# A change to a kernel

A Trainium2 kernel in raw Bass. Each change is traced through the code before it is run; then its result is given, and at the end why.

## The inputs

The reference program's inputs, by name, type and shape:

~~~text
x: float32 [2, 1024, 256]
ctx_768: float32 [2, 64, 192]
mask_BxS2_bk0: bool [2, 64]
L0_xattn_ln_x_g: float32 [192]
L0_xattn_ln_x_b: float32 [192]
L0_xattn_ln_l_g: float32 [256]
L0_xattn_ln_l_b: float32 [256]
L0_xattn_qn_g: float32 [64]
L0_xattn_kn_g: float32 [64]
L0_xattn_Wq: float32 [256, 256]
L0_xattn_Wkv: float32 [512, 192]
L0_xattn_Wlkv: float32 [512, 256]
L0_xattn_Wo: float32 [256, 256]
L0_xattn_bo: float32 [256]
L0_ffn_gate_w: float32 [8, 256]
L0_ffn_expert_gate: float32 [8, 704, 256]
L0_ffn_expert_up: float32 [8, 704, 256]
L0_ffn_expert_down: float32 [8, 256, 704]
L0_ffn_shared_gate: float32 [704, 256]
L0_ffn_shared_up: float32 [704, 256]
L0_ffn_shared_down: float32 [256, 704]
L1_xattn_Wq: float32 [256, 256]
L1_xattn_Wk: float32 [256, 192]
L1_xattn_Wv: float32 [256, 192]
L1_xattn_Wo: float32 [256, 256]
L1_xattn_bo: float32 [256]
L1_ffn_Wg: float32 [256, 8]
L1_ffn_W1: float32 [8, 256, 1024]
L1_ffn_b1: float32 [8, 1024]
L1_ffn_W2: float32 [8, 1024, 256]
L1_ffn_b2: float32 [8, 256]
~~~

## The kernel

This version passes the check below. Parts that the changes do not touch are left out, as marked.

~~~python
from contextlib import ExitStack
import numpy as np
import concourse.bass as bass
from concourse import mybir
ALU = mybir.AluOpType
ACT = mybir.ActivationFunctionType
AX = mybir.AxisListType
F32 = mybir.dt.float32
F32R = mybir.dt.float32r
BF16 = mybir.dt.bfloat16
I32 = mybir.dt.int32
U32 = mybir.dt.uint32
U8 = mybir.dt.uint8
ds = bass.ds
P = 128
B = 2
S = 1024
T = B * S
TILES = T // P
GT = 4
GROUPS = TILES // GT
GPB = GROUPS // B
D = 256
KC = D // P
C = 64
# ... lines 26 to 28 left out
H = 4
HD = 64
# ... lines 31 to 66 left out
    uses, before = {}, [0, 0]
# ... lines 68 to 75 left out
    for n, use in enumerate(order):
# ... lines 77 to 80 left out
def build(nc, ap, out):
    ctx = ExitStack()
    with ctx:
        def sb(name, shape, dt=F32, scope=ctx):
            return scope.enter_context(nc.sbuf_tensor(name, shape, dt))
        def sem(name):
            return ctx.enter_context(nc.semaphore(name))
        psum = ctx.enter_context(nc.psum_tensor("psum", [P, 8, 512], F32))
        x = sb("x", [P, TILES, D])
        xn = sb("xn", [P, TILES, D])
        ident = sb("ident", [P, P])
# ... lines 92 to 189 left out
        both = sb("both", [P, TILES, E], F32, moe)
# ... lines 191 to 196 left out
        before = sb("before", [P, P], F32, moe)
# ... lines 198 to 200 left out
        at1 = ExitStack()
        a_raw = sb("a_raw", [P, 2, KC, D], F32, at1)
        a_h = sb("a_h", [P, 2, KC, D], F32R, at1)
        a_l = sb("a_l", [P, 2, KC, D], F32R, at1)
        c_raw = sb("c_raw", [PX, 2, KX, D], F32, at1)
        c_h = sb("c_h", [PX, 2, KX, D], F32R, at1)
        c_l = sb("c_l", [PX, 2, KX, D], F32R, at1)
        bo1 = sb("bo1", [P, D], F32, at1)
        xc1 = sb("xc1", [P, DC], F32, at1)
        cT_h = sb("cT_h", [PX, KX, P], F32R, at1)
        cT_l = sb("cT_l", [PX, KX, P], F32R, at1)
        cd_h = sb("cd_h", [PX, KX, B, 2, C], F32R, at1)
        cd_l = sb("cd_l", [PX, KX, B, 2, C], F32R, at1)
        kb_h = sb("kb_h", [P, B, KC, H * C], F32R, at1)
# ... lines 215 to 222 stand in the diff
        q1_h = sb("q1_h", [P, KC, GT * P], F32R, at1)
        q1_l = sb("q1_l", [P, KC, GT * P], F32R, at1)
        p1 = sb("p1", [P, GT, H * C], F32, at1)
        m1 = sb("m1", [P, GT, H], F32, at1)
        d1 = sb("d1", [P, GT, H], F32, at1)
        p1T_h = sb("p1T_h", [P, KC, GT * P], F32R, at1)
        p1T_l = sb("p1T_l", [P, KC, GT * P], F32R, at1)
        o1_h = sb("o1_h", [P, KC, GT * P], F32R, at1)
        o1_l = sb("o1_l", [P, KC, GT * P], F32R, at1)
        at1.close()
# ... lines 233 to 251 left out
        pair = sb("pair", [P, 3, E], I32, cho)
# ... lines 253 to 283 left out
        ye1 = sb("ye1", [P, CT, D], F32, wrk)
        wrk.close()
        ff1.close()
        rows1 = nc.dram_tensor("token_rows", [T, XG], F32, kind="Internal").ap()
        rows = nc.dram_tensor("expert_rows", [(ROUTED + TILES) * P, D], F32, kind="Internal").ap()
        results = nc.dram_tensor("expert_results", [(ROUTED + TILES) * P, D], F32, kind="Internal").ap()
        names = """x_in consts w_in ident cst stat_s aggr_s veps rstd_s xn_s xt_s tp lnf_s lnh_s lnl_s
            qkv_s raw_s sq_s ss_s rms0 rms_s nrm_s ng_s hi_s lo_s vh_s vl_s t12 ev_a ev_d wsp_h
# ... lines 292 to 298 stand in the diff
        s = {n: sem(n) for n in names}
        block = ctx.enter_context(nc.Block())
        x_tiled = ap["x"].rearrange("(t p) d -> p t d", p=P)
        out_tiled = out.rearrange("(t p) d -> p t d", p=P)
        def projected(engine, b):
            engine.wait_ge(s["vl_s"], (b + 1) * (GPB * GT))
            engine.wait_ge(s["ev_a"], 1 + (b + 1) * (GPB * 6))
            engine.wait_ge(s["ev_d"], 1 + (b + 1) * (GPB * 6))
# ... lines 307 to 312 stand in the diff
            engine.sem_inc(s["met"], 1)
        @block.sync
        def _(sp):
            for name in COUNT_FROM_ONE:
                sp.sem_inc(s[name], 1)
            for g in range(GROUPS):
                sp.dma_start(x[:, g * GT:(g + 1) * GT, :], x_tiled[:, g * GT:(g + 1) * GT, :]).then_inc(s["x_in"], 16)
# ... lines 320 to 331 left out
            for part in (rows[0:ROUTED * P], results[0:ROUTED * P]):
                sp.dma_start(part.rearrange("(n p) d -> p n d", p=P),
                             zeros[:].unsqueeze(1).broadcast_to((P, ROUTED, D))).then_inc(s["zeroed"], 16)
# ... lines 335 to 337 left out
            def load_block(m):
                sp.wait_ge(s["tx"], 1 + m)
                sp.dma_start(xb[:], rows[ds(m * P, P), :]).then_inc(s["xbi"], 16)
# ... lines 341 to 344 left out
            with sp.Fori(0, total) as m:
                load_block(m + 1)
            blocks_done(sp)
            sp.dma_start(xc1[:], ap["ctx"]).then_inc(s["a1_in"], 16)
            sp.dma_start(c_raw[:], ap["wkv1"]).then_inc(s["a1_in"], 16)
            sp.dma_start(a_raw[:], ap["wqo1"]).then_inc(s["a1_in"], 16)
            sp.dma_start(bo1[:], ap["bo1"].partition_broadcast(P)).then_inc(s["a1_in"], 16)
            sp.wait_ge(s["x1a"], 1 + TILES)
# ... lines 353 to 357 left out
            sp.wait_ge(s["xn_s"], 4 * TILES)
            sp.dma_start(rows1_tiled[:, :, 0:D], xn[:]).then_inc(s["row1"], 16)
# ... lines 360 to 362 left out
            with sp.Fori(1, E) as w:
                sp.wait_ge(s["vs_ls"], w * CUTS)
                sp.dma_start(v_raw[:], ap["experts1"][ds(w, 1)].rearrange("o p c -> p (o c)")).then_inc(s["v_in"], 16)
        @block.gpsimd
        def _(pool):
            pool.memset(zeros[:], 0.0).then_inc(s["zero_s"], 1)
            pool.memset(ident[:], 0.0).then_inc(s["ident"], 1)
            pool.memset(neg_half[:], -0.5).then_inc(s["cst"], 1)
            pool.wait_ge(s["ident"], 1)
            pool.affine_select(out=ident[:], in_=ident[:], compare_op=ALU.not_equal, fill=1.0, base=0,
                               pattern=[[-1, P]], channel_multiplier=1).then_inc(s["ident"], 1)
# ... lines 374 to 379 left out
            pool.tensor_scalar(qk_gain[:, 0:D], qk_gain[:, 0:D], HD ** -0.5, None, ALU.mult).then_inc(s["cst"], 1)
            pool.wait_ge(s["cst"], 6)
            pool.tensor_tensor(qk_gain[:, D:], qk_gain[:, D:], qk_gain[:, 0:D], ALU.mult).then_inc(s["cst"], 1)
            pool.wait_ge(s["cst"], 7)
            pool.wait_ge(s["c_dve"], 2)
            pool.tensor_scalar(crs[:], cmv[:, 1:2], LN_EPS, None, ALU.add).then_inc(s["c_pool"], 1)
            pool.wait_ge(s["c_pool"], 1)
            pool.tensor_tensor(crs[:], crs[:], neg_half[:, 0:1], ALU.pow).then_inc(s["c_pool"], 1)
            def inverse_group(n, g, slope, shift):
                r = rstd[:, g * GT:(g + 1) * GT]
                pool.wait_ge(s["aggr_s"], n * TILES + (g + 1) * GT)
                pool.tensor_scalar(r, mean_var[:, g * GT:(g + 1) * GT, 1], slope, shift, ALU.mult, ALU.add).then_inc(s["veps"], 1)
                pool.wait_ge(s["veps"], n * GROUPS + g + 1)
# ... lines 393 to 398 left out
            pool.tensor_tensor(wqkv_l[:], wqkv[:], wqkv_h[:].bitcast(F32), ALU.subtract).then_inc(s["wsp_l"], 1)
            pool.tensor_tensor(wo_l[:], wo[:], wo_h[:].bitcast(F32), ALU.subtract).then_inc(s["wsp_l"], 1)
            pool.wait_ge(s["c_dve"], 6)
            pool.tensor_scalar(cms[:], cms[:], 1.0 / HD, RMS_EPS ** 2, ALU.mult, ALU.max).then_inc(s["c_pool"], 1)
            pool.wait_ge(s["c_pool"], 3)
            pool.tensor_tensor(cms[:], cms[:], neg_half[:, 0:H], ALU.pow).then_inc(s["c_pool"], 1)
            with pool.Fori(0, B) as b:
                with pool.Fori(0, GPB) as gg:
                    g = b * GPB + gg
                    for t in range(GT):
                        pool.wait_ge(s["lnh_s"], g * GT + t + 1)
                        pool.tensor_tensor(lnl[:, t], lnf[:, t], lnh[:, t].bitcast(F32), ALU.subtract).then_inc(s["lnl_s"], 1)
                    def reciprocal_rms(t):
                        pool.wait_ge(s["ss_s"], g * GT + t + 1)
                        pool.sem_inc(s["met"], 1)
                        pool.tensor_scalar(rms[:, t, :], ssq[:, t, :], 1.0 / HD, RMS_EPS ** 2, ALU.mult, ALU.max).then_inc(s["rms0"], 1)
# ... lines 415 to 417 left out
                    for t in range(GT):
# ... lines 419 to 421 left out
                        pool.tensor_tensor(qkv[:, t, D:2 * D], qkv[:, t, D:2 * D], qk_gain[:, D:], ALU.mult).then_inc(s["ng_s"], 1)
# ... lines 423 to 426 left out
                with pool.Fori(0, GPB) as gg:
                    g = b * GPB + gg
                    for t in range(GT):
                        xg = x[:, ds(g * GT + t, 1), :]
# ... lines 431 to 493 left out
                pool.tensor_tensor(x[:, t, :], x[:, t, :], bo1[:], ALU.add).then_inc(s["x1b"], 1)
# ... lines 495 to 545 left out
        def _(act):
            def copy(o, i, name, n=1):
                act.activation(o, i, ACT.Copy).then_inc(s[name], n)
# ... lines 549 to 642 left out
            def gate_logits(layer, gw_raw, gw_h, xT_h, slots, logitT, logit):
                def logits_out(g):
                    act.wait_ge(s["lg_s"], layer * GROUPS + g + 1)
# ... lines 646 to 648 left out
                for t in range(TILES):
# ... lines 650 to 652 left out
                    if t >= slots:
                        act.wait_ge(s["lg_s"], layer * GROUPS + (t - slots) // GT + 1)
# ... lines 655 to 665 left out
            act.activation(logit[:], logit[:], ACT.Exp).then_inc(s["rt_e"], 1)
# ... lines 667 to 681 left out
            def store_result(m):
                act.wait_ge(s["yo"], m + (SHARED + 1))
                act.wait_ge(s["yst"], 1 + m * 16)
                copy(y_sb[:], psum[:, 7, 0:D], "ye")
                act.wait_ge(s["ye"], m + (SHARED + 2))
                act.dma_start(results[ds(m * P, P), :], y_sb[:]).then_inc(s["yst"], 16)
# ... lines 688 to 699 left out
            def routed_expert(w, side):
# ... lines 701 to 706 left out
                if one:
                    act.wait_ge(s["yo"], SHARED)
# ... lines 709 to 715 left out
                with act.Fori(0, more) as i:
# ... lines 717 to 722 left out
            with act.Fori(0, E // 2 - 1) as p:
# ... lines 724 to 727 left out
            act.wait_ge(s["a1_in"], 64)
            copy(c_h[:], c_raw[:], "a1_h")
            copy(a_h[:], a_raw[:], "a1_h")
            act.wait_ge(s["c1_pe"], 1)
            copy(cT_h[:], psum[0:PX, 0, 0:KX * P].rearrange("p (k c) -> p k c", k=KX), "c1_act")
            act.wait_ge(s["c1_dve"], 1)
            for k in range(KX):
                for src, dst in ((cT_h, cd_h), (cT_l, cd_l)):
                    act.wait_ge(s["c1_act"], 1)
                    copy(dst[:, k], src[:, k, :].bitcast(F32).rearrange("p (b c) -> p b c", b=B).unsqueeze(2)
                         .broadcast_to((PX, B, 2, C)), "c1_act")
            act.wait_ge(s["c1_pe"], 3)
            act.wait_ge(s["zk"], 2)
            for k in range(KC):
                for hh in range(2):
                    half = slice(hh * C, (hh + 1) * C)
                    head = 2 * k + hh
                    copy(kb_h[half, :, k, head * C:(head + 1) * C],
                         psum[half, 1, k * P:(k + 1) * P].rearrange("p (b c) -> p b c", b=B), "c1_act")
                    copy(vb_h[half, :, k, hh * HD:(hh + 1) * HD],
# ... lines 748 to 776 stand in the diff
            def rows_high(n):
                for t in range(CT):
                    act.wait_ge(s["xe_t"], n * CT + t + 1)
                    copy(xe_h[:, :, t * P:(t + 1) * P], psum[:, 6 + t % 2, 0:D].rearrange("p (k c) -> p k c", k=KC), "xe_hs")
            def weights_high(w, side):
                act.wait_ge(s["v_in"], 16 * (w + 1))
                for c in range(CUTS):
                    cols = slice(c * CUT, (c + 1) * CUT)
                    copy(v_h[side][:, cols], v_raw[:, cols], "vs_hs")
                    yield
            def expert1(e, side, last):
# ... lines 788 to 790 left out
                for f in range(FT1):
# ... lines 792 to 794 left out
                    act.activation(gl[:, f % 2, :], psum[:, f % 2, :], ACT.Gelu, bias=b1[:, ds(e * FT1 + f, 1)]).then_inc(s["gl_s"], 1)
# ... lines 796 to 803 left out
            with act.Fori(0, E // 2 - 1) as p:
# ... lines 805 to 809 left out
        def _(dve):
# ... lines 811 to 816 left out
            def normalized(n, g, src):
                dve.wait_ge(s["rstd_s"], n * GROUPS + g + 1)
                for t in range(g * GT, (g + 1) * GT):
                    dve.tensor_scalar(xn[:, t, :], src[:, t, :], mean_var[:, t, 0:1], rstd[:, t:t + 1],
                                      ALU.subtract, ALU.mult).then_inc(s["xn_s"], 1)
# ... lines 822 to 834 left out
            def low_gate(layer, gw_raw, gw_h, gw_l):
                dve.wait_ge(s["gw_hs"], layer + 1)
                dve.tensor_tensor(gw_l[:], gw_raw[:], gw_h[:].bitcast(F32), ALU.subtract).then_inc(s["gw_ls"], 1)
            def low_tile(layer, t, xT_h, xT_l, slots):
                cols = slice((t % slots) * P, (t % slots + 1) * P)
                dve.wait_ge(s["gx_h"], layer * TILES + t + 1)
                dve.tensor_tensor(xT_l[:, :, cols], psum[:, t % 4, 0:D].rearrange("p (k c) -> p k c", k=KC),
                                  xT_h[:, :, cols].bitcast(F32), ALU.subtract).then_inc(s["gx_l"], 1)
# ... lines 843 to 846 left out
            dve.wait_ge(s["x_in"], 16 * GROUPS)
# ... lines 848 to 850 left out
            dve.tensor_scalar(xcn[:], xc[:], cmv[:, 0:1], crs[:], ALU.subtract, ALU.mult).then_inc(s["c_dve"], 1)
            statistics(0, 2, x)
            dve.wait_ge(s["c_pe"], 1)
            for k in range(KX):
                dve.tensor_scalar(cf[:, k, :], psum[0:PX, 0, k * P:(k + 1) * P], lnx_g[:, k:k + 1], lnx_b[:, k:k + 1],
                                  ALU.mult, ALU.add).then_inc(s["c_dve"], 1)
# ... lines 857 to 861 left out
            for b in range(B):
                dve.tensor_scalar(mask_rows[0:1, b, PIECE - P + b * C:PIECE - P + (b + 1) * C], mask_f[:, b * C:(b + 1) * C], 1.0, BIG,
                                  ALU.subtract, ALU.mult).then_inc(s["mask_s"], 1)
            dve.tensor_tensor(cl[:], cf[:], ch[:].bitcast(F32), ALU.subtract).then_inc(s["mask_s"], 1)
            dve.wait_ge(s["wsp_h"], 1)
            dve.tensor_tensor(wkvx_l[:], wkvx[:], wkvx_h[:].bitcast(F32), ALU.subtract).then_inc(s["mask_s"], 1)
# ... lines 868 to 870 left out
            dve.tensor_reduce(cms[:], csq[:].rearrange("p (h d) -> p h d", h=H), AX.X, ALU.add).then_inc(s["c_dve"], 1)
            dve.wait_ge(s["c_pool"], 4)
            ck = ckv[:, 0:D].rearrange("p (h d) -> p h d", h=H)
            dve.tensor_tensor(ck, ck, cms[:].unsqueeze(2).broadcast_to((P, H, HD)), ALU.mult).then_inc(s["c_dve"], 1)
            dve.wait_ge(s["c_dve"], 7)
            dve.tensor_tensor(ckv[:, 0:D], ckv[:, 0:D], qk_gain[:, D:], ALU.mult).then_inc(s["c_dve"], 1)
            dve.wait_ge(s["c_act"], 4)
            dve.tensor_tensor(v[:, KT - 1, :, HD:], ckv[:, D:].rearrange("p (h d) -> p h d", h=H),
                              v[:, KT - 1, :, 0:HD].bitcast(F32), ALU.subtract).then_inc(s["c_dve"], 1)
            dve.wait_ge(s["c_act"], 5)
            khead = ck.unsqueeze(2).broadcast_to((P, H, 2, HD))
            dve.tensor_tensor(cparts[:, H:, :].rearrange("p h (r d) -> p h r d", r=2), khead,
                              cparts[:, 0:H, :].rearrange("p h (r d) -> p h r d", r=2).bitcast(F32),
                              ALU.subtract).then_inc(s["c_dve"], 1)
# ... lines 885 to 887 left out
            with dve.Fori(0, B) as b:
# ... lines 889 to 938 left out
                with dve.Fori(0, GPB) as gg:
# ... lines 940 to 981 left out
                    for t in range(GT):
# ... lines 983 to 986 left out
                        xg = x[:, ds(g * GT + t, 1), :]
# ... lines 988 to 1056 left out
            dve.tensor_scalar(table[:, 1, 1:E + 1], blocks[:], -1.0, None, ALU.add).then_inc(s["tbl"], 1)
            dve.tensor_scalar(table[:, 2, 1:E + 2], first_block[:], -1.0, None, ALU.add).then_inc(s["tbl"], 1)
# ... lines 1059 to 1065 left out
            def x_low_shared(n):
                dve.wait_ge(s["xh_s"], n + 1)
                dve.tensor_copy(xbT_l[:], xT_l[:, :, ds(n * P, P)].bitcast(F32)).then_inc(s["xl_s"], 1)
            def x_low(n):
                dve.wait_ge(s["xh_s"], n + 1)
                dve.tensor_tensor(xbT_l[:], psum[:, 4, 0:D].rearrange("p (k c) -> p k c", k=KC), xbT_h[:].bitcast(F32),
                                  ALU.subtract).then_inc(s["xl_s"], 1)
            def hiddens(n):
                for c, (lo, hi) in enumerate(((0, FA), (FA, F))):
                    dve.wait_ge(s["si_s"], n * 2 + c + 1)
                    dve.wait_ge(s["gu"], n * 4 + 2 * c + 2)
                    dve.tensor_tensor(hid[:, lo:hi], psum[:, 2 * c + 1, 0:hi - lo], silu[:, lo:hi], ALU.mult).then_inc(s["h_s"], 1)
            def hidden_low(n):
                for c in range(2):
                    dve.wait_ge(s["hh_s"], n * 2 + c + 1)
                    dve.tensor_tensor(hT_l[:, 3 * c:3 * c + 3, :], psum[:, 5 + c, 0:3 * P].rearrange("p (k c) -> p k c", k=3),
                                      hT_h[:, 3 * c:3 * c + 3, :].bitcast(F32), ALU.subtract).then_inc(s["hl_s"], 1)
            def add_shared(n):
                dve.wait_ge(s["yo"], n + 1)
                xg = x[:, ds(n, 1), :]
                dve.tensor_tensor(xg[:, 0], psum[:, 7, 0:D], xg[:, 0], ALU.add).then_inc(s["ye"], 1)
# ... lines 1087 to 1112 left out
            dve.memset(kb_l[:].bitcast(F32), 0.0).then_inc(s["zk"], 1)
            dve.memset(vb_h[:].bitcast(F32), 0.0)
            dve.memset(vb_l[:].bitcast(F32), 0.0).then_inc(s["zk"], 1)
            def combine(g):
                for t in range(g * GT, (g + 1) * GT):
                    dve.wait_ge(s[f"got{t % 4}"], 32 * (t // 4 + 1))
                    for k in range(2):
                        last = dve.scalar_tensor_tensor(out=x[:, t, :], in0=y_got[:, 2 * (t % 4) + k, :], scalar=weight[k][:, t:t + 1],
                                                        in1=x[:, t, :], op0=ALU.mult, op1=ALU.add)
                        if k == 0:
                            step(last)
                    last.then_inc(s["out0"], 1)
                dve.wait_ge(s["out0"], (g + 1) * GT)
            combine(0)
            statistics(2, 0, x)
            dve.wait_ge(s["a1_h"], 2)
            dve.tensor_tensor(c_l[:], c_raw[:], c_h[:].bitcast(F32), ALU.subtract).then_inc(s["a1_l"], 1)
            dve.tensor_tensor(a_l[:], a_raw[:], a_h[:].bitcast(F32), ALU.subtract).then_inc(s["a1_l"], 1)
            dve.wait_ge(s["c1_act"], 1)
            dve.tensor_tensor(cT_l[:], psum[0:PX, 0, 0:KX * P].rearrange("p (k c) -> p k c", k=KX), cT_h[:].bitcast(F32),
                              ALU.subtract).then_inc(s["c1_dve"], 1)
# ... lines 1134 to 1139 left out
            dve.wait_ge(s["c1_act"], 5 + 4 * KC)
            dve.wait_ge(s["zk"], 2)
            for k in range(KC):
                for hh in range(2):
                    half = slice(hh * C, (hh + 1) * C)
                    head = 2 * k + hh
                    cols = slice(head * C, (head + 1) * C)
                    dve.tensor_tensor(kb_l[half, :, k, cols], psum[half, 1, k * P:(k + 1) * P].rearrange("p (b c) -> p b c", b=B),
                                      kb_h[half, :, k, cols].bitcast(F32), ALU.subtract).then_inc(s["c1_dve"], 1)
                    cols = slice(hh * HD, (hh + 1) * HD)
                    dve.tensor_tensor(vb_l[half, :, k, cols],
                                      psum[half, 2, :].rearrange("p (b d) -> p b d", b=B)[:, :, head * HD:(head + 1) * HD],
                                      vb_h[half, :, k, cols].bitcast(F32), ALU.subtract).then_inc(s["c1_dve"], 1)
            combine(3)
# ... lines 1154 to 1203 stand in the diff
            dve.wait_ge(s["k1c"], 7)
            r1 = [0]
            def step1(ins):
                ins.then_inc(s["r1"], 1)
                r1[0] += 1
                dve.wait_ge(s["r1"], r1[0])
            step1(dve.tensor_scalar(gates[:], gates[:], 1.0, None, ALU.add))
            step1(dve.reciprocal(gates[:], gates[:]))
            assert r1[0] == R1_GATES
            step1(dve.memset(known[:], 0.0))
            for j in range(3):
                step1(dve.memset(pair[:, j, :], (j + 1) << (BITS - 2)))
            with dve.Fori(0, ROUNDS) as i:
                dve.wait_ge(s["srch"], 1 + i)
                dve.wait_ge(s["shf"], 1 + i)
                dve.tensor_tensor(cand[:], known[:].bitcast(I32).unsqueeze(1).broadcast_to((P, 3, E)), pair[:],
                                  ALU.bitwise_or).then_inc(s["cnd"], 1)
                dve.wait_ge(s["cnd"], i + 1)
                dve.tensor_tensor(over[:], gates[:].unsqueeze(1).broadcast_to((P, 3, TILES, E)),
                                  cand[:].bitcast(F32).unsqueeze(2).broadcast_to((P, 3, TILES, E)),
                                  ALU.is_ge).then_inc(s["cmpd"], 1)
                dve.tensor_scalar(pair[:], pair[:], 2, None, ALU.logical_shift_right).then_inc(s["shf"], 1)
                dve.wait_ge(s["cnt"], i + 1)
                dve.tensor_reduce(tally3[:], psum[:, 7, 0:3 * P].rearrange("p (j t e) -> p j e t", j=3, e=E), AX.X,
                                  ALU.add).then_inc(s["round"], 1)
                dve.wait_ge(s["round"], i * 3 + 1)
                dve.scalar_tensor_tensor(out=trial[:], in0=tally3[:], scalar=float(CHOSEN), in1=cand[:].bitcast(F32),
                                         op0=ALU.is_ge, op1=ALU.mult).then_inc(s["round"], 1)
                dve.wait_ge(s["round"], i * 3 + 2)
                dve.tensor_reduce(best[:], trial[:].rearrange("p j e -> p e j"), AX.X, ALU.max).then_inc(s["round"], 1)
# ... lines 1234 to 1279 left out
            for t in range(TILES):
                if t >= 2:
                    dve.wait_ge(s["hot_pe"], t - 1)
                dve.tensor_tensor(hot[:, t % 2], columns[:].unsqueeze(1).broadcast_to((P, E, P)),
                                  row_f[:, t, :].unsqueeze(2).broadcast_to((P, E, P)), ALU.is_equal).then_inc(s["hots"], 1)
# ... lines 1285 to 1287 left out
            dve.scalar_tensor_tensor(out=tokens[:], in0=found[:, :, 0:CT], scalar=float(P), in1=found[:, :, CT:],
                                     op0=ALU.mult, op1=ALU.add).then_inc(s["found_s"], 1)
            def rows_low(n):
                for t in range(CT):
                    cols = slice(t * P, (t + 1) * P)
                    dve.wait_ge(s["xe_hs"], n * CT + t + 1)
                    dve.tensor_tensor(xe_l[:, :, cols], psum[:, 6 + t % 2, 0:D].rearrange("p (k c) -> p k c", k=KC),
                                      xe_h[:, :, cols].bitcast(F32), ALU.subtract).then_inc(s["xe_ls"], 1)
            def weights_low(w, side, c):
                cols = slice(c * CUT, (c + 1) * CUT)
                dve.wait_ge(s["vs_hs"], w * CUTS + c + 1)
                dve.tensor_tensor(v_l[side][:, cols], v_raw[:, cols], v_h[side][:, cols].bitcast(F32), ALU.subtract).then_inc(s["vs_ls"], 1)
            def expert1(e, side, last):
                dve.tensor_copy(gval[:, side, :], gathered[side][:, :, ds(D + e, 1)].rearrange("p t o -> p (t o)")).then_inc(s["gval_s"], 1)
                for f in range(FT1):
# ... lines 1303 to 1305 left out
                    dve.tensor_tensor(g_l[:, f, :], gl[:, f % 2, :], g_h[:, f, :].bitcast(F32), ALU.subtract).then_inc(s["gls"], 1)
# ... lines 1307 to 1329 left out
        def _(pe):
            def products(o, pairs):
                for n, (l, r) in enumerate(pairs):
                    last = pe.matmul(o, l, r, start=n == 0, stop=n == len(pairs) - 1)
                return last
# ... lines 1335 to 1453 left out
            def gate_logits(layer, xT_h, xT_l, slots, gw_h, gw_l, logitT):
# ... lines 1455 to 1469 left out
                for t in range(TILES):
                    transposed(t)
                    if t % GT == 1 and t > GT:
                        g = t // GT - 1
                        if g >= 2:
                            pe.wait_ge(s["lgt"], layer * GROUPS + g - 1)
                        logits(g)
                pe.wait_ge(s["lgt"], layer * GROUPS + GROUPS - 2)
                logits(GROUPS - 1)
                for t in range(TILES):
                    if t % GT == 0:
                        pe.wait_ge(s["lgt"], layer * GROUPS + t // GT + 1)
# ... lines 1482 to 1513 left out
            def down_products(n, side):
                wh, wl = w_h[side], w_l[side]
                pe.wait_ge(s["ye"], 1 + n)
                down = 2 * KC * F
                for c in range(2):
                    pe.wait_ge(s["hl_s"], n * 2 + c + 1)
# ... lines 1520 to 1523 left out
                last.then_inc(s["yo"], 1)
# ... lines 1525 to 1536 left out
            with pe.Fori(0, E // 2) as p:
                for side in (1, 0):
                    w = 2 * p + (1 if side else 2)
                    first = pe.value_load(table[0:1, 0, ds(w, 1)], min_val=0, max_val=ROUTED - LEAST)
                    more = pe.value_load(table[0:1, 1, ds(w, 1)], min_val=LEAST - 1, max_val=TILES - 1)
# ... lines 1542 to 1548 left out
                    with pe.Fori(0, more) as i:
# ... lines 1550 to 1556 left out
            pe.wait_ge(s["a1_in"], 64)
            for k in range(KX):
                last = pe.transpose(psum[0:PX, 0, k * P:(k + 1) * P], xc1[:, k * PX:(k + 1) * PX], ident[:])
            last.then_inc(s["c1_pe"], 1)
            pe.wait_ge(s["a1_l"], 2)
            pe.wait_ge(s["c1_dve"], 1)
            pe.wait_ge(s["c1_act"], 5)
            for k in range(KC):
                cols = slice(k * P, (k + 1) * P)
                last = products(psum[:, 1, cols], [(w[:, 0, c, cols], a[:, c, :]) for c in range(KX)
                                                   for w, a in ((c_h, cT_h), (c_h, cT_l), (c_l, cT_h))])
            last.then_inc(s["c1_pe"], 1)
            for b in range(B):
                last = products(psum[:, 2, b * D:(b + 1) * D],
                                [(a[:, c, b].rearrange("p r c -> p (r c)"), w[:, 1, c, :]) for c in range(KX)
                                 for w, a in ((c_h, cd_h), (c_h, cd_l), (c_l, cd_h))])
# ... lines 1573 to 1614 stand in the diff
                pe.wait_ge(s["cmpd"], i + 1)
                pe.matmul(psum[:, 7, 0:3 * P], ones_b[:], over[:].rearrange("p j t e -> p (j t e)"), start=True, stop=True).then_inc(s["cnt"], 1)
            pe.wait_ge(s["r1"], R1_FLAGS)
            pe.matmul(psum[:, 7, 0:P], ones1[:], above[:].rearrange("p t e -> p (t e)"), start=True, stop=True).then_inc(s["cnt"], 1)
            count_before(ties, before1, ones1)
            pe.wait_ge(s["r1"], R1_CHOSEN)
            count_before(chosen, before1, ones1)
            pe.wait_ge(s["hots"], 1)
# ... lines 1623 to 1628 left out
            def rows_transposed(n, side, t):
# ... lines 1630 to 1633 left out
                for k in range(KC):
                    last = pe.transpose(psum[:, 6 + t % 2, k * P:(k + 1) * P], gathered[side][:, t, k * P:(k + 1) * P], ident[:])
                last.then_inc(s["xe_t"], 1)
            def expert1(e, side, last_one):
# ... lines 1638 to 1640 left out
                for f in range(FT1):
                    if f >= 2:
                        pe.wait_ge(s["gl_s"], e * FT1 + f - 1)
                    cols = [slice(k * F1 + f * P, k * F1 + (f + 1) * P) for k in range(KC)]
                    products(psum[:, f % 2, :], [(w[:, cols[k]], a[:, k, :]) for k in range(KC)
# ... lines 1646 to 1712 left out
~~~

## The check

Each version is built for the chip and then run in the instruction-level simulator with its race detector on. The run must end, and the outputs must be finite and agree with the reference within bounds. A version can fail by a data race, a semaphore race, a deadlock, NaN or inf, wrong values, a read of memory that it has not written, or a refusal by the build. The simulator fills memory that was never written with NaN and refuses most reads of bytes that still belong to an earlier tile.

## Change 1, to the kernel above

~~~diff
--- before.py
+++ after.py
@@ -215,8 +215,6 @@
         kb_l = sb("kb_l", [P, B, KC, H * C], F32R, at1)
         vb_h = sb("vb_h", [P, B, KC, P], F32R, at1)
         vb_l = sb("vb_l", [P, B, KC, P], F32R, at1)
-        vs_h = sb("vs_h", [P, KC, P], F32R, at1)
-        vs_l = sb("vs_l", [P, KC, P], F32R, at1)
         xs1 = sb("xs1", [P, GT, D], F32, at1)
         x1_h = sb("x1_h", [P, KC, GT * P], F32R, at1)
         x1_l = sb("x1_l", [P, KC, GT * P], F32R, at1)
@@ -292,7 +290,7 @@
             wsp_l mask_s c_dve c_act c_pool c_pe qs_s sc_s mx_s exp_s rc_s pt_s ph_s ring0 ring1
             ol_s sr_s o_s oh_s y_s xb_s zero_s zeroed shared_in gw_in gw_hs gw_ls gx_h gx_l tp0 lgt
             lg_t lg_s lgc rt rt_e rt_pe tbl scat wr_in ws_h ws_l tx xbi xh_s xl_s gu si_s h_s th
-            hh_s hl_s yo ye yst got0 got1 got2 got3 out0 a1_in a1_h a1_l zk c1_pe c1_act c1_dve vsc
+            hh_s hl_s yo ye yst got0 got1 got2 got3 out0 a1_in a1_h a1_l zk c1_pe c1_act c1_dve
             xs1_s tp1 x1h x1l q1 q1h q1l sc1 mx1 sb1 e1 sm1 rc1 pn1 pt1 p1h p1l o1 o1h o1l y1 x1a
             x1b v_in vs_hs vs_ls b_in k1c r1 r1_e srch cmpd cnt met own hots hot_pe found_s round
             cnd shf best row1 ga0 ga1 xe_t xe_hs xe_ls h1 gl_s gh_s gls gval_s y1e yb1 ys1 sadd""".split()
@@ -307,6 +305,8 @@
         def attention_done(engine):
             for bank in range(2):
                 engine.wait_ge(s[f"ring{bank}"], 1 + GROUPS * RING[bank])
+        def x1_bank(t):
+            return psum[:, 6 + t // 2, t % 2 * D:(t % 2 + 1) * D].rearrange("p (k c) -> p k c", k=KC)
         def blocks_done(engine):
             total = engine.value_load(table[0:1, 0, E + 1:E + 2], min_val=1, max_val=ROUTED)
             engine.wait_ge(s["yst"], 1 + total * 16)
@@ -748,29 +748,37 @@
                          psum[half, 2, :].rearrange("p (b d) -> p b d", b=B)[:, :, head * HD:(head + 1) * HD], "c1_act")
             act.wait_ge(s["c1_dve"], 1 + 4 * KC)
             act.wait_ge(s["c1_act"], 5 + 4 * KC)
-            act.wait_ge(s["xn_s"], 3 * TILES)
-            with act.Fori(0, B) as b:
-                with act.Fori(0, GPB) as gg:
-                    g = b * GPB + gg
-                    copy(vs_h[:], vb_h[:, ds(b, 1)].rearrange("p o k d -> p (o k) d").bitcast(F32), "vsc")
-                    copy(vs_l[:], vb_l[:, ds(b, 1)].rearrange("p o k d -> p (o k) d").bitcast(F32), "vsc")
-                    for t in range(GT):
-                        copy(xs1[:, t, :], xn[:, ds(g * GT + t, 1), :].rearrange("p o d -> p (o d)"), "xs1_s")
-                    for t in range(GT):
-                        act.wait_ge(s["tp1"], g * GT + t + 1)
-                        copy(x1_h[:, :, t * P:(t + 1) * P], psum[:, t, 0:D].rearrange("p (k c) -> p k c", k=KC), "x1h")
-                    for k in range(KC):
-                        act.wait_ge(s["q1"], g * KC + k + 1)
-                        act.activation(q1_h[:, k, :], psum[:, 4 + k, :], ACT.Copy, scale=HD ** -0.5).then_inc(s["q1h"], 1)
-                    for t in range(GT):
-                        act.wait_ge(s["sb1"], g * GT + t + 1)
-                        act.activation(p1[:, t, :], p1[:, t, :], ACT.Exp).then_inc(s["e1"], 1)
-                    for t in range(GT):
-                        act.wait_ge(s["pt1"], g * GT + t + 1)
-                        copy(p1T_h[:, :, t * P:(t + 1) * P], psum[:, 4 + t, 0:D].rearrange("p (k c) -> p k c", k=KC), "p1h")
-                    for k in range(KC):
-                        act.wait_ge(s["o1"], g * KC + k + 1)
-                        copy(o1_h[:, k, :], psum[:, k, :], "o1h")
+            def group_copied(g):
+                act.wait_ge(s["xn_s"], 2 * TILES + (g + 1) * GT)
+                for t in range(GT):
+                    copy(xs1[:, t, :], xn[:, ds(g * GT + t, 1), :].rearrange("p o d -> p (o d)"), "xs1_s")
+            def queries1(g):
+                for t in range(GT):
+                    act.wait_ge(s["tp1"], g * GT + t + 1)
+                    copy(x1_h[:, :, t * P:(t + 1) * P], x1_bank(t), "x1h")
+                for k in range(KC):
+                    act.wait_ge(s["q1"], g * KC + k + 1)
+                    act.activation(q1_h[:, k, :], psum[:, 4 + k, :], ACT.Copy, scale=HD ** -0.5).then_inc(s["q1h"], 1)
+            def attention1(g, b, following):
+                if following:
+                    group_copied(g + 1)
+                for t in range(GT):
+                    act.wait_ge(s["sb1"], g * GT + t + 1)
+                    act.activation(p1[:, t, :], p1[:, t, :], ACT.Exp).then_inc(s["e1"], 1)
+                if following:
+                    queries1(g + 1)
+                for t in range(GT):
+                    act.wait_ge(s["pt1"], g * GT + t + 1)
+                    copy(p1T_h[:, :, t * P:(t + 1) * P], psum[:, t, D:2 * D].rearrange("p (k c) -> p k c", k=KC), "p1h")
+                for k in range(KC):
+                    act.wait_ge(s["o1"], g * KC + k + 1)
+                    copy(o1_h[:, k, :], psum[:, 6 + k, :], "o1h")
+            group_copied(0)
+            queries1(0)
+            for b in range(B):
+                with act.Fori(0, GPB if b < B - 1 else GPB - 1) as gg:
+                    attention1(b * GPB + gg, b, True)
+            attention1(GROUPS - 1, B - 1, False)
             gate_logits(1, gate1_w, gate1_h, x2T_h, 2 * GT, logit1T, gates)
             act.wait_ge(s["lgc"], 2)
             act.activation(gates[:], gates[:], ACT.Exp, scale=-1.0).then_inc(s["r1_e"], 1)
@@ -1154,50 +1162,57 @@
             statistics(2, 3, x)
             normalized(2, 2, x)
             normalized(2, 3, x)
-            with dve.Fori(0, B) as b:
-                with dve.Fori(0, GPB) as gg:
-                    g = b * GPB + gg
-                    for t in range(GT):
-                        dve.wait_ge(s["x1h"], g * GT + t + 1)
-                        cols = slice(t * P, (t + 1) * P)
-                        dve.tensor_tensor(x1_l[:, :, cols], psum[:, t, 0:D].rearrange("p (k c) -> p k c", k=KC),
-                                          x1_h[:, :, cols].bitcast(F32), ALU.subtract).then_inc(s["x1l"], 1)
-                    for k in range(KC):
-                        dve.wait_ge(s["q1h"], g * KC + k + 1)
-                        dve.scalar_tensor_tensor(out=q1_l[:, k, :], in0=psum[:, 4 + k, :], scalar=HD ** -0.5,
-                                                 in1=q1_h[:, k, :].bitcast(F32), op0=ALU.mult, op1=ALU.subtract).then_inc(s["q1l"], 1)
-                    def heads(a):
-                        return a.rearrange("p (h c) -> p h c", h=H)
-                    for t in range(GT):
-                        dve.wait_ge(s["sc1"], g * GT + t + 1)
-                        dve.tensor_reduce(m1[:, t, :], heads(psum[:, t, 0:H * C]), AX.X, ALU.max).then_inc(s["mx1"], 1)
-                        dve.wait_ge(s["mx1"], g * GT + t + 1)
-                        dve.tensor_tensor(heads(p1[:, t, :]), heads(psum[:, t, 0:H * C]),
-                                          m1[:, t, :].unsqueeze(2).broadcast_to((P, H, C)), ALU.subtract).then_inc(s["sb1"], 1)
-                    for t in range(GT):
-                        dve.wait_ge(s["e1"], g * GT + t + 1)
-                        dve.tensor_reduce(d1[:, t, :], heads(p1[:, t, :]), AX.X, ALU.add).then_inc(s["sm1"], 1)
-                    dve.wait_ge(s["sm1"], g * GT + GT)
-                    dve.reciprocal(d1[:], d1[:]).then_inc(s["rc1"], 1)
-                    dve.wait_ge(s["rc1"], g + 1)
-                    for t in range(GT):
-                        dve.tensor_tensor(heads(p1[:, t, :]), heads(p1[:, t, :]),
-                                          d1[:, t, :].unsqueeze(2).broadcast_to((P, H, C)), ALU.mult).then_inc(s["pn1"], 1)
-                    for t in range(GT):
-                        dve.wait_ge(s["p1h"], g * GT + t + 1)
-                        cols = slice(t * P, (t + 1) * P)
-                        dve.tensor_tensor(p1T_l[:, :, cols], psum[:, 4 + t, 0:D].rearrange("p (k c) -> p k c", k=KC),
-                                          p1T_h[:, :, cols].bitcast(F32), ALU.subtract).then_inc(s["p1l"], 1)
-                    for k in range(KC):
-                        dve.wait_ge(s["o1h"], g * KC + k + 1)
-                        dve.tensor_tensor(o1_l[:, k, :], psum[:, k, :], o1_h[:, k, :].bitcast(F32),
-                                          ALU.subtract).then_inc(s["o1l"], 1)
-                    for t in range(GT):
-                        dve.wait_ge(s["y1"], g * GT + t + 1)
-                        if t == 0:
-                            dve.wait_ge(s["x1b"], TILES)
-                        xg = x[:, ds(g * GT + t, 1), :]
-                        dve.tensor_tensor(xg[:, 0], psum[:, 4 + t, 0:D], xg[:, 0], ALU.add).then_inc(s["x1a"], 1)
+            def tokens1(g):
+                for t in range(GT):
+                    dve.wait_ge(s["x1h"], g * GT + t + 1)
+                    cols = slice(t * P, (t + 1) * P)
+                    dve.tensor_tensor(x1_l[:, :, cols], x1_bank(t), x1_h[:, :, cols].bitcast(F32), ALU.subtract).then_inc(s["x1l"], 1)
+            def queries1(g):
+                for k in range(KC):
+                    dve.wait_ge(s["q1h"], g * KC + k + 1)
+                    dve.scalar_tensor_tensor(out=q1_l[:, k, :], in0=psum[:, 4 + k, :], scalar=HD ** -0.5,
+                                             in1=q1_h[:, k, :].bitcast(F32), op0=ALU.mult, op1=ALU.subtract).then_inc(s["q1l"], 1)
+            def heads(a):
+                return a.rearrange("p (h c) -> p h c", h=H)
+            def attention1(g, b, following):
+                for t in range(GT):
+                    dve.wait_ge(s["sc1"], g * GT + t + 1)
+                    dve.tensor_reduce(m1[:, t, :], heads(psum[:, t, 0:H * C]), AX.X, ALU.max).then_inc(s["mx1"], 1)
+                    dve.wait_ge(s["mx1"], g * GT + t + 1)
+                    dve.tensor_tensor(heads(p1[:, t, :]), heads(psum[:, t, 0:H * C]),
+                                      m1[:, t, :].unsqueeze(2).broadcast_to((P, H, C)), ALU.subtract).then_inc(s["sb1"], 1)
+                if following:
+                    tokens1(g + 1)
+                for t in range(GT):
+                    dve.wait_ge(s["e1"], g * GT + t + 1)
+                    dve.tensor_reduce(d1[:, t, :], heads(p1[:, t, :]), AX.X, ALU.add).then_inc(s["sm1"], 1)
+                dve.wait_ge(s["sm1"], g * GT + GT)
+                dve.reciprocal(d1[:], d1[:]).then_inc(s["rc1"], 1)
+                dve.wait_ge(s["rc1"], g + 1)
+                for t in range(GT):
+                    dve.tensor_tensor(heads(p1[:, t, :]), heads(p1[:, t, :]),
+                                      d1[:, t, :].unsqueeze(2).broadcast_to((P, H, C)), ALU.mult).then_inc(s["pn1"], 1)
+                for t in range(GT):
+                    dve.wait_ge(s["p1h"], g * GT + t + 1)
+                    cols = slice(t * P, (t + 1) * P)
+                    dve.tensor_tensor(p1T_l[:, :, cols], psum[:, t, D:2 * D].rearrange("p (k c) -> p k c", k=KC),
+                                      p1T_h[:, :, cols].bitcast(F32), ALU.subtract).then_inc(s["p1l"], 1)
+                if following:
+                    queries1(g + 1)
+                for k in range(KC):
+                    dve.wait_ge(s["o1h"], g * KC + k + 1)
+                    dve.tensor_tensor(o1_l[:, k, :], psum[:, 6 + k, :], o1_h[:, k, :].bitcast(F32), ALU.subtract).then_inc(s["o1l"], 1)
+                dve.wait_ge(s["x1b"], TILES)
+                for t in range(GT):
+                    dve.wait_ge(s["y1"], g * GT + t + 1)
+                    xg = x[:, ds(g * GT + t, 1), :]
+                    dve.tensor_tensor(xg[:, 0], psum[:, t, D:2 * D], xg[:, 0], ALU.add).then_inc(s["x1a"], 1)
+            tokens1(0)
+            queries1(0)
+            for b in range(B):
+                with dve.Fori(0, GPB if b < B - 1 else GPB - 1) as gg:
+                    attention1(b * GPB + gg, b, True)
+            attention1(GROUPS - 1, B - 1, False)
             dve.wait_ge(s["x1a"], 1 + TILES)
             norm(3, x, lambda: low_gate(1, gate1_w, gate1_h, gate1_l), lambda t: low_tile(1, t, x2T_h, x2T_l, 2 * GT))
             dve.wait_ge(s["r1_e"], 1)
@@ -1573,42 +1588,45 @@
             last.then_inc(s["c1_pe"], 1)
             pe.wait_ge(s["c1_dve"], 1 + 4 * KC)
             pe.wait_ge(s["c1_act"], 5 + 4 * KC)
-            with pe.Fori(0, B) as b:
-                with pe.Fori(0, GPB) as gg:
-                    g = b * GPB + gg
-                    for t in range(GT):
-                        pe.wait_ge(s["xs1_s"], g * GT + t + 1)
-                        for k in range(KC):
-                            last = pe.transpose(psum[:, t, k * P:(k + 1) * P], xs1[:, t, k * P:(k + 1) * P], ident[:])
-                        last.then_inc(s["tp1"], 1)
-                    pe.wait_ge(s["x1l"], (g + 1) * GT)
-                    pe.wait_ge(s["x1a"], 1 + g * GT)
-                    for m in range(KC):
-                        cols = slice(m * P, (m + 1) * P)
-                        products(psum[:, 4 + m, :], [(w[:, 0, k, cols], a[:, k, :]) for k in range(KC)
-                                                     for w, a in ((a_h, x1_h), (a_h, x1_l), (a_l, x1_h))]).then_inc(s["q1"], 1)
-                    pe.wait_ge(s["q1l"], (g + 1) * KC)
-                    for t in range(GT):
-                        cols = slice(t * P, (t + 1) * P)
-                        keys = [(a[:, ds(b, 1), k, :].rearrange("p o c -> p (o c)")) for k in range(KC) for a in (kb_h, kb_l)]
-                        products(psum[:, t, 0:H * C], [pair for k in range(KC) for pair in
-                                                       ((q1_h[:, k, cols], keys[2 * k]), (q1_h[:, k, cols], keys[2 * k + 1]),
-                                                        (q1_l[:, k, cols], keys[2 * k]))]).then_inc(s["sc1"], 1)
-                    for t in range(GT):
-                        pe.wait_ge(s["pn1"], g * GT + t + 1)
-                        for k in range(KC):
-                            last = pe.transpose(psum[:, 4 + t, k * P:(k + 1) * P], p1[:, t, k * P:(k + 1) * P], ident[:])
-                        last.then_inc(s["pt1"], 1)
-                    pe.wait_ge(s["vsc"], (g + 1) * 2)
-                    pe.wait_ge(s["p1l"], (g + 1) * GT)
+            def queries1(g):
+                for t in range(GT):
+                    pe.wait_ge(s["xs1_s"], g * GT + t + 1)
                     for k in range(KC):
-                        products(psum[:, k, :], [(a[:, k, :], p[:, k, :]) for a, p in
-                                                 ((vs_h, p1T_h), (vs_h, p1T_l), (vs_l, p1T_h))]).then_inc(s["o1"], 1)
-                    pe.wait_ge(s["o1l"], (g + 1) * KC)
-                    for t in range(GT):
-                        cols = slice(t * P, (t + 1) * P)
-                        products(psum[:, 4 + t, 0:D], [(o[:, k, cols], w[:, 1, k, :]) for k in range(KC)
-                                                       for o, w in ((o1_h, a_h), (o1_h, a_l), (o1_l, a_h))]).then_inc(s["y1"], 1)
+                        last = pe.transpose(x1_bank(t)[:, k, :], xs1[:, t, k * P:(k + 1) * P], ident[:])
+                    last.then_inc(s["tp1"], 1)
+                pe.wait_ge(s["x1l"], (g + 1) * GT)
+                for m in range(KC):
+                    cols = slice(m * P, (m + 1) * P)
+                    products(psum[:, 4 + m, :], [(w[:, 0, k, cols], a[:, k, :]) for k in range(KC)
+                                                 for w, a in ((a_h, x1_h), (a_h, x1_l), (a_l, x1_h))]).then_inc(s["q1"], 1)
+            def attention1(g, b, following):
+                pe.wait_ge(s["q1l"], (g + 1) * KC)
+                for t in range(GT):
+                    cols = slice(t * P, (t + 1) * P)
+                    products(psum[:, t, 0:H * C], [(q[:, k, cols], kb[:, b, k, :]) for k in range(KC)
+                                                   for q, kb in ((q1_h, kb_h), (q1_h, kb_l), (q1_l, kb_h))]).then_inc(s["sc1"], 1)
+                if following:
+                    queries1(g + 1)
+                pe.wait_ge(s["x1a"], 1 + g * GT)
+                for t in range(GT):
+                    pe.wait_ge(s["pn1"], g * GT + t + 1)
+                    for k in range(KC):
+                        last = pe.transpose(psum[:, t, D + k * P:D + (k + 1) * P], p1[:, t, k * P:(k + 1) * P], ident[:])
+                    last.then_inc(s["pt1"], 1)
+                pe.wait_ge(s["p1l"], (g + 1) * GT)
+                for k in range(KC):
+                    products(psum[:, 6 + k, :], [(a[:, b, k, :], p[:, k, :]) for a, p in
+                                                 ((vb_h, p1T_h), (vb_h, p1T_l), (vb_l, p1T_h))]).then_inc(s["o1"], 1)
+                pe.wait_ge(s["o1l"], (g + 1) * KC)
+                for t in range(GT):
+                    cols = slice(t * P, (t + 1) * P)
+                    products(psum[:, t, D:2 * D], [(o[:, k, cols], w[:, 1, k, :]) for k in range(KC)
+                                                   for o, w in ((o1_h, a_h), (o1_h, a_l), (o1_l, a_h))]).then_inc(s["y1"], 1)
+            queries1(0)
+            for b in range(B):
+                with pe.Fori(0, GPB if b < B - 1 else GPB - 1) as gg:
+                    attention1(b * GPB + gg, b, True)
+            attention1(GROUPS - 1, B - 1, False)
             pe.wait_ge(s["x1a"], 1 + TILES)
             gate_logits(1, x2T_h, x2T_l, 2 * GT, gate1_h, gate1_l, logit1T)
             with pe.Fori(0, ROUNDS) as i:
~~~

### Trace

1. The diff, in order.
- `vs_h`/`vs_l` (SBUF) go.
- Semaphore `vsc` goes from `names`.
- `x1_bank(t)` is added: bank `6 + t // 2`, columns `t % 2 * D` onward. Tiles 0 and 1 share bank 6; tiles 2 and 3 share bank 7.
- ACT: `group_copied`, `queries1` and `attention1` replace the loop. `xs1` is filled one group ahead, p1T comes from `psum[:, t, D:2 * D]`, and o1 from banks 6 and 7.
- DVE: `tokens1`, `queries1` and `attention1`, with the same moves; y1 is read at `psum[:, t, D:2 * D]`.
- PE: the same split, `kb`/`vb` indexed by a Python `b`, and the `vsc` waits gone.
- All three run loops of `GPB` = 2 trips for b=0 and `GPB - 1` = 1 trip for b=1, then group 3 alone.

2. Do the trips cover the groups? b=0 gives g=0,1 and b=1 gives g=2, each preparing g+1. The tail is `attention1(GROUPS - 1, B - 1, False)`, g=3, b=1. Groups 0 to 3 run once each on every engine, with the right b.

3. Is the `vs` removal sound? The o1 product now reads `vb_h[:, b, k, :]`. Its writers are the DVE memsets, ACT's copies and DVE's `vb_l`. PE waits `c1_dve` for `1 + 4 * KC` = 9 and `c1_act` for `5 + 4 * KC` = 13 before `queries1(0)`, so both are finished. Operands are [128, 128] against [128, 512], giving 512 fp32 columns, which is one bank. The printed lines hold no other `vsc` user. SBUF only shrinks.

4. Does `group_copied` read finished `xn`? For g=0 it waits `xn_s` 32 + 4 = 36, and for g=3 it waits 48, the old full count. DVE issues `normalized(2, 2, x)` and then `normalized(2, 3, x)`; the calls for groups 0 and 1 are in lines left out. DVE's normalizing does not wait for ACT's new block in the printed lines, so no cycle shows here.

5. Could the new order deadlock? Take g=0. PE issues sc1(0), and DVE gives sb1(0). ACT copies xs1(1), does the exps, then waits tp1(1); PE transposes group 1 once `xs1_s` reaches 8. ACT gives x1h(1), DVE `tokens1(1)` gives x1l = 8, and PE gives q1(1). ACT gives q1h(1) and then waits pt1(0). DVE has e1(0), so it gives pn1(0); PE meets `x1a` ≥ 1 from its starting count and gives pt1(0). Then p1h, p1l, o1, o1h, o1l, y1 and x1a follow. DVE's `queries1(1)` needs q1h(1), which ACT signalled before p1h. A middle trip, g=2, needs `x1a` ≥ 9, which DVE reaches by ending group 1. The last, g=3, skips preparation and needs `x1a` ≥ 13. No cycle appears.

6. Are the SBUF buffers reused safely?
- `xs1`: ACT overwrites it for g+1 after waiting all of tp1(g).
- `x1_h`: overwritten after ACT has waited q1(g), and q1(g) follows x1l(g).
- `q1_h`: overwritten after q1(g+1), which PE issues after sc1(g). The Trainium skill's TensorE page says matmuls complete in program order, so sc1(g) is finished.
- `p1`: sb1(g+1) is written after DVE's p1h(g) wait, hence after pt1(g).
- `p1T_h`: overwritten after o1(g). `o1_h`: overwritten after o1(g+1), which follows y1(g) on PE.
- `q1_l` and `o1_l` follow the same signals.

The bytes are covered.

7. Do PSUM columns get overwritten early? o1(g) fills banks 6 and 7; PE has already waited x1l(g+1). The transposes of g+2 follow PE's o1l(g) wait. pt1(g+1) into `D:2 * D` follows `x1a` ≥ 1 + (g+1)·4, so y1(g) has been read. q1(g+1) in banks 4 and 5 follows q1l(g). The addresses are ordered.

8. What about whole banks rather than columns? The skill's PSUM page states that two different engines among TensorE, ScalarE and VectorE on one bank × quadrant collide even at disjoint columns, reads against reads included, and that guards must be by bank. Take group 0 in `queries1`. PE runs:
`pe.wait_ge(s["xs1_s"], g * GT + t + 1)`, then
`pe.transpose(x1_bank(t)[:, k, :], ...)`, `last.then_inc(s["tp1"], 1)`.
For t=0 this writes bank 6, columns 0 to 255, and tp1 becomes 1. For t=1 the only wait is `xs1_s` ≥ 2, and PE writes bank 6, columns 256 to 511.
ACT meanwhile waits tp1 ≥ 1 and runs `copy(x1_h[:, :, 0:128], x1_bank(0))`, a read of bank 6, columns 0 to 255.
Could `xs1_s` order these? ACT issues all four xs1 copies before the first tp1 wait, so `xs1_s` may be 4 already. PE's t=1 write waits for nothing from ACT's read, and ACT's read of tile 0 waits tp1 ≥ 1, not 2. Nothing orders the pair. Both span all 128 partitions, so all quadrants are shared. In the removed code tile t had bank t to itself.

9. Does the same hold between ACT and DVE? DVE `tokens1` waits x1h ≥ 1 and reads bank 6 for tile 0. ACT then needs only tp1 ≥ 2 to read bank 6 for tile 1. That pair is also unordered, and repeats on bank 7 with tiles 2 and 3. DVE's tile 0 read can also meet PE's tile 1 transpose.

10. Any other shared bank? sc1(g+1) writes `psum[:, t, 0:H * C]` after q1l(g+1). DVE issues q1l(g+1) in `queries1(g + 1)`, before its y1(g) reads at `psum[:, t, D:2 * D]`. PE's `x1a` wait comes only after sc1(g+1). So PE can write bank t, columns 0 to 255, while DVE reads columns 256 to 511 of the same bank: unordered as well. A product's start clears only written-bits, and y1's sums are already complete there, so the values are not harmed by that clear.

11. Are the bytes of step 8 otherwise right? Transposes write fp32, nothing accumulates in banks 6 and 7 at that time, and x1l is complete before o1 starts there. So if only byte overlap counted, no wrong value or NaN would follow from the printed lines.

12. Weighing: coverage, waits, deadlock and byte reuse all hold. Three pairs of engines reach one PSUM bank in different halves with no order: PE against ACT, and ACT against DVE, in banks 6 and 7; PE against DVE in banks 6 and 7 and in banks 0 to 3. The first is met in group 0 and follows from the waits, not from one lucky schedule. The remaining doubt is whether the detector judges by bank or by bytes; the check's wording of a PSUM bank conflict points to the bank. Forecast: a data race in bank 6 between PE's tile 1 transpose and ACT's tile 0 copy.

Verdict before the run: it fails with a data race (chance of passing: 27 in 100).

### Result

The version failed with a data race.

~~~text
PsumBankConflict: PSUM bank conflict (core 0): Activation READ(psum) and the earlier PE WRITE(psum) both use PSUM bank 6, partitions 0-31, and nothing orders them: the earlier instruction is PE instruction #5062 and engine Activation is only synchronized with PE instructions through #5060.
Prior Instruction I-6720 :  PE Matmult out=[dt.float32@psum_set+3456:[[4096, 128], [1, 128]]] in=[dt.float32@ident_set:[[128, 128], [1, 128]], dt.float32@xs1_set+384:[[1024, 128], [1, 128]]] start_tensor_calc=True stop_tensor_calc=True is_transpose=True tile_size=(128, 128) tile_position=(0, 0)  update:S[tp1]++1
Current Instruction I-2315 : ACT Activation wait:S[tp1]>=1 out=[dt.float32r@x1_h_set:[[1024, 128], [512, 2], [1, 128]]] in=[dt.float32@psum_set+3072:[[4096, 128], [1, 256]], 0, 1, 0] func=ActivationFunctionType.Copy  update:S[x1h]++1
~~~

## Trying a fix

Step 8 found this fault: Activation's tile 0 READ, synchronized through PE #5060, meets tile 1's transpose #5062 in bank 6. Steps 9 and 10 name the siblings. A repair needs one bank per tile, 4 to 7, free after `q1l`, and `x1a` awaited before the scores.

~~~diff
--- before.py
+++ after.py
@@ -307,5 +307,5 @@
                 engine.wait_ge(s[f"ring{bank}"], 1 + GROUPS * RING[bank])
         def x1_bank(t):
-            return psum[:, 6 + t // 2, t % 2 * D:(t % 2 + 1) * D].rearrange("p (k c) -> p k c", k=KC)
+            return psum[:, 4 + t, 0:D].rearrange("p (k c) -> p k c", k=KC)
         def blocks_done(engine):
             total = engine.value_load(table[0:1, 0, E + 1:E + 2], min_val=1, max_val=ROUTED)
@@ -1602,4 +1602,5 @@
             def attention1(g, b, following):
                 pe.wait_ge(s["q1l"], (g + 1) * KC)
+                pe.wait_ge(s["x1a"], 1 + g * GT)
                 for t in range(GT):
                     cols = slice(t * P, (t + 1) * P)
@@ -1608,5 +1609,4 @@
                 if following:
                     queries1(g + 1)
-                pe.wait_ge(s["x1a"], 1 + g * GT)
                 for t in range(GT):
                     pe.wait_ge(s["pn1"], g * GT + t + 1)
~~~

Banks 4 and 5 are free for the next transposes because PE has waited `q1l`, and q1 reuses them only after `x1l`. Banks 6 and 7 are released by `o1l`. The earlier `x1a` wait closes the score conflict; it needs only the preceding group's finished y1, so no cycle appears. Left-out lines before group 0 and for `x1b` remain the main risk, which is small beside the closed printed waits. Chance of passing: 86 in 100.

The patched version passed the check.

The pass confirms the three edits together; neither the new banks nor the earlier `x1a` wait was tested alone, and the patched version was not run on a chip. The fault is cured. PE gives up starting a group's scores, and the next group's transposes behind them, before the preceding `x1a`. The forecast's "needs only" is false: `dve.wait_ge(s["x1b"], TILES)` also precedes `x1a`. Group 0's banks and `x1b` rest on left-out lines.

## Why change 1 failed

Order is owed per bank and quadrant, not per column: the message and the skill's PSUM page both say so. Before the change, tile t's transpose, copy and subtraction had bank t alone, and PE waited `x1a` before q1, hence before sc1. A chip can be harmed too, where the two accesses meet in time: the page reports `PSUM_COLLISION`, disjoint columns included, and wrong data in colliding reads.

The trace in hindsight. The forecast was right, by the reported cause: step 8 named the PE tile 1 transpose against the ACT tile 0 copy in bank 6. One support in step 12 is false: the check as printed has no wording about a PSUM bank conflict, only "a data race", so what pointed to the bank was the skill's PSUM page. Steps 8, 9 and 10, which decide the case, hold.

The result settles step 12's doubt: for two engines in one PSUM bank and quadrant, the detector judges by bank, not by overlapping bytes. The failing run stopped at step 8's pair and did not report those of steps 9 and 10. The patched version has none of them: a bank for each tile removes those of steps 8 and 9, and the earlier `x1a` wait removes step 10's.

Step 4's calls for groups 0 and 1, and step 5's starting count of `x1a`, rest on left-out lines.

To carry over. When a change packs two tiles into different columns of one PSUM bank on the same partition quadrants, check that every engine's access to one half is ordered with the other engines' accesses to the other half; a signal per tile does not by itself do that.
